# A change to a kernel

A Trainium2 kernel in Tile. Each change is traced through the code before it is run; then its result is given, and at the end why.

## The inputs

The reference program's inputs, by name, type and shape:

~~~text
L0_attn_x: float32 [8, 512, 512]
L0_attn_W_in: float32 [2048, 512]
L0_attn_conv_w: float32 [1024, 1, 4]
L0_attn_conv_b: float32 [1024]
L0_attn_W_x: float32 [33, 1024]
L0_attn_A_log: float32 [1024, 16]
L0_attn_dt_bias: float32 [1024]
L0_attn_out_W: float32 [512, 1024]
L0_attn_D: float32 [1024]
L0_ffn_ln1_w: float32 [512]
L0_ffn_ln2_w: float32 [512]
L0_ffn_Wq: float32 [512, 512]
L0_ffn_Wk: float32 [512, 512]
L0_ffn_Wv: float32 [512, 512]
L0_ffn_Wo: float32 [512, 512]
L0_ffn_A: float32 [512, 16]
L0_ffn_B: float32 [16, 2048]
L0_ffn_W_in_base: float32 [2048, 512]
L0_ffn_W_up_base: float32 [2048, 512]
L0_ffn_W_down: float32 [512, 2048]
~~~

## The kernel

This version passes the check below.

~~~python
import math
from contextlib import ExitStack
import concourse.bass as bass
import concourse.tile as tile
from concourse import mybir
from concourse._compat import with_exitstack
from concourse.bass import ts
from concourse.masks import make_identity
F32 = mybir.dt.float32
AF = mybir.ActivationFunctionType
ALU = mybir.AluOpType
AX = mybir.AxisListType
PSUM = bass.MemoryType.PSUM
DRAM = bass.MemoryType.DRAM
P = 128
NB = 8
S = 512
DM = 512
KT = DM // P
TT = S // P
DI = 1024
ND = DI // P
NS = 16
NH = 16
HD = DM // NH
HG = NH * HD // P
NF = 2048 // P
R = 16
LN_EPS = 1e-5
RMS_EPS = 1e-6
MOD_SCALE = 0.1
MASKED = -1e30
QD = 32
@with_exitstack
def mamba_gated_ffn_kernel(
    ctx: ExitStack,
    tc: tile.TileContext,
    x: bass.AP,
    w_in: bass.AP,
    conv_w: bass.AP,
    conv_b: bass.AP,
    w_x: bass.AP,
    a_log: bass.AP,
    dt_bias: bass.AP,
    out_w: bass.AP,
    d_skip: bass.AP,
    ln1_w: bass.AP,
    ln2_w: bass.AP,
    w_q: bass.AP,
    w_k: bass.AP,
    w_v: bass.AP,
    w_o: bass.AP,
    lora_a: bass.AP,
    lora_b: bass.AP,
    w_ffn: bass.AP,
    out: bass.AP,
):
    nc = tc.nc
    const = ctx.enter_context(tc.tile_pool(name="const", bufs=1))
    dram = ctx.enter_context(tc.tile_pool(name="scratch", bufs=1, space=DRAM))
    scr_x = [dram.tile([P, 2 * KT, S], F32, tag=f"scr_x{b}", name=f"scr_x{b}") for b in range(NB)]
    scr_m = [dram.tile([R, S], F32, tag=f"scr_m{b}", name=f"scr_m{b}") for b in range(NB)]
    scr_p = [dram.tile([2 * NS + 1, S], F32, tag=f"scr_p{b}", name=f"scr_p{b}") for b in range(NB)]
    scr_c = [dram.tile([DI, S], F32, tag=f"scr_c{b}", name=f"scr_c{b}") for b in range(NB)]
    scr_a = dram.tile([NS, DI], F32, tag="scr_a", name="scr_a")
    ident = const.tile([P, P], F32, tag="ident", name="ident")
    make_identity(nc, ident)
    stats = const.tile([P, NB, TT, 2], F32, tag="stats", name="stats")
    with ExitStack() as c1:
        wp = c1.enter_context(tc.tile_pool(name="a_w", bufs=1))
        row = c1.enter_context(tc.tile_pool(name="a_row", bufs=8))
        big = c1.enter_context(tc.tile_pool(name="a_big", bufs=2))
        sm = c1.enter_context(tc.tile_pool(name="a_small", bufs=4))
        pp = c1.enter_context(tc.tile_pool(name="a_p", bufs=8))
        ps_s = c1.enter_context(tc.tile_pool(name="a_ps_s", bufs=2, space=PSUM))
        ps_mm = c1.enter_context(tc.tile_pool(name="a_ps_mm", bufs=2, space=PSUM))
        ps_o = c1.enter_context(tc.tile_pool(name="a_ps_o", bufs=1, space=PSUM))
        xts = {}
        def load_x(b):
            xts[b] = []
            for tt in range(TT):
                xt = row.tile([P, DM], F32, tag="xt", name=f"xt_{b}_{tt}")
                nc.sync.dma_start(xt, x[b, ts(tt, P), :])
                xts[b].append(xt)
        load_x(0)
        ln1 = wp.tile([P, KT], F32, tag="ln1", name="ln1")
        nc.gpsimd.dma_start(ln1, ln1_w)
        ln2 = wp.tile([P, KT], F32, tag="ln2", name="ln2")
        nc.gpsimd.dma_start(ln2, ln2_w)
        a_sb = wp.tile([P, KT, R], F32, tag="a_sb", name="a_sb")
        nc.gpsimd.dma_start(a_sb, lora_a)
        wq = wp.tile([P, HG, KT, P], F32, tag="wq", name="wq")
        wk = wp.tile([P, HG, KT, P], F32, tag="wk", name="wk")
        wv = wp.tile([P, KT, DM], F32, tag="wv", name="wv")
        wo = wp.tile([P, KT, DM], F32, tag="wo", name="wo")
        nc.sync.dma_start(wv, w_v)
        nc.sync.dma_start(wq, w_q)
        nc.sync.dma_start(wk, w_k)
        nc.sync.dma_start(wo, w_o)
        eps_ln = wp.tile([P, 1], F32, tag="eps_ln", name="eps_ln")
        nc.vector.memset(eps_ln, LN_EPS)
        eps_rms = wp.tile([P, 1], F32, tag="eps_rms", name="eps_rms")
        nc.vector.memset(eps_rms, RMS_EPS)
        mask = wp.tile([P, P], F32, tag="mask", name="mask")
        nc.gpsimd.memset(mask, 0.0)
        nc.gpsimd.affine_select(
            out=mask, in_=mask, pattern=[[-1, P]], compare_op=ALU.is_ge,
            fill=MASKED, base=0, channel_multiplier=1,
        )
        woa = wp.tile([P, HG, R], F32, tag="woa", name="woa")
        for hg in range(HG):
            ps = ps_mm.tile([P, 512], F32, tag="mm", name=f"ps_woa_{hg}")
            for jt in range(KT):
                nc.tensor.matmul(
                    ps[:, :R], lhsT=wo[:, jt, ts(hg, P)], rhs=a_sb[:, jt, :],
                    start=(jt == 0), stop=(jt == KT - 1),
                )
            nc.vector.tensor_copy(woa[:, hg, :], ps[:, :R])
        scale = 1.0 / math.sqrt(HD)
        xhT, x1 = {}, {}
        norm, vals, qks, mods, outs = {}, {}, {}, {}, {}
        def normalise(b):
            xt = xts.pop(b)
            mv = sm.tile([P, TT, 2], F32, tag="mv", name=f"mv_{b}")
            for tt in range(TT):
                st = sm.tile([P, nc.vector.BN_STATS_DIM], F32, tag="bn", name=f"bn_{b}_{tt}")
                nc.vector.bn_stats(out=st, in_=xt[tt])
                nc.vector.bn_aggr(out=mv[:, tt, :], in_=st)
            sd = sm.tile([P, TT], F32, tag="sd", name=f"sd_{b}")
            nc.scalar.activation(sd, mv[:, :, 1], AF.Sqrt, bias=eps_ln)
            nc.vector.tensor_copy(stats[:, b, :, 0], mv[:, :, 0])
            nc.vector.reciprocal(stats[:, b, :, 1], sd)
            rstd = stats[:, b, :, 1]
            v2 = sm.tile([P, TT], F32, tag="v2", name=f"v2_{b}")
            nc.vector.tensor_tensor(v2, mv[:, :, 1], rstd, ALU.mult)
            nc.vector.tensor_tensor(v2, v2, rstd, ALU.mult)
            sd2 = sm.tile([P, TT], F32, tag="sd2", name=f"sd2_{b}")
            nc.scalar.activation(sd2, v2, AF.Sqrt, bias=eps_rms)
            rs2 = sm.tile([P, TT], F32, tag="rs2", name=f"rs2_{b}")
            nc.vector.reciprocal(rs2, sd2)
            norm[b] = []
            for tt in range(TT):
                n = row.tile([P, DM], F32, tag="xn", name=f"xn_{b}_{tt}", bufs=5)
                nc.vector.tensor_scalar(
                    n, xt[tt], stats[:, b, tt, 0:1], stats[:, b, tt, 1:2],
                    ALU.subtract, ALU.mult,
                )
                h = row.tile([P, DM], F32, tag="xh", name=f"xh_{b}_{tt}", bufs=5)
                nc.scalar.activation(h, n, AF.Copy, scale=rs2[:, tt : tt + 1])
                norm[b].append((n, h))
            xhT[b] = big.tile([P, 2 * KT, S], F32, tag="xnhT", name=f"xnhT_{b}")
            x1[b] = big.tile([P, KT, S], F32, tag="x1T", name=f"x1T_{b}")
            vals[b] = big.tile([P, TT, DM], F32, tag="v_sb", name=f"v_{b}")
        def turn(b, kt):
            ps = ps_mm.tile([P, 512], F32, tag="mm", name=f"ps_xn_{b}_{kt}")
            for tt in range(TT):
                nc.tensor.transpose(ps[:, ts(tt, P)], norm[b][tt][0][:, ts(kt, P)], ident)
            nc.vector.tensor_copy(xhT[b][:, kt, :], ps)
            ps = ps_mm.tile([P, 512], F32, tag="mm", name=f"ps_xh_{b}_{kt}")
            for tt in range(TT):
                nc.tensor.transpose(ps[:, ts(tt, P)], norm[b][tt][1][:, ts(kt, P)], ident)
            nc.scalar.activation(x1[b][:, kt, :], ps, AF.Copy, scale=ln1[:, kt : kt + 1])
            nc.vector.tensor_scalar(
                xhT[b][:, KT + kt, :], ps, ln2[:, kt : kt + 1], None, ALU.mult
            )
            if kt == KT - 1:
                nc.gpsimd.dma_start(scr_x[b], xhT[b])
        def values(b, tt):
            ps = ps_mm.tile([P, 512], F32, tag="mm", name=f"ps_v_{b}_{tt}")
            for kt in range(KT):
                nc.tensor.matmul(
                    ps, lhsT=x1[b][:, kt, ts(tt, P)], rhs=wv[:, kt, :],
                    start=(kt == 0), stop=(kt == KT - 1),
                )
            nc.scalar.copy(vals[b][:, tt, :], ps)
        def query_key(b, hg, w, nm):
            ps = ps_mm.tile([P, 512], F32, tag="mm", name=f"ps_{nm}_{b}_{hg}")
            for kt in range(KT):
                nc.tensor.matmul(
                    ps, lhsT=w[:, hg, kt, :], rhs=x1[b][:, kt, :],
                    start=(kt == 0), stop=(kt == KT - 1),
                )
            t = pp.tile([P, S], F32, tag=nm, name=f"{nm}_{b}_{hg}", bufs=2)
            if nm == "q":
                nc.scalar.copy(t, ps)
            else:
                nc.vector.tensor_copy(t, ps)
            qks[b, hg, nm] = t
        def probabilities(b, hg, qt, i):
            qT, kT = qks[b, hg, "q"], qks[b, hg, "k"]
            w = (qt + 1) * P
            at = f"{b}_{hg}_{qt}_{i}"
            sc = ps_s.tile([P, 2, 512], F32, tag="s", name=f"s_{at}")
            for n in range(2):
                h = 2 * i + n
                nc.tensor.matmul(
                    sc[:, n, :w], lhsT=qT[ts(h, HD), ts(qt, P)], rhs=kT[ts(h, HD), :w],
                    start=True, stop=True,
                )
            nc.vector.tensor_tensor(
                sc[:, :, qt * P : w], sc[:, :, qt * P : w],
                mask.unsqueeze(1).to_broadcast([P, 2, P]), ALU.add,
            )
            mx = sm.tile([P, 2], F32, tag="mx", name=f"mx_{at}")
            nc.vector.reduce_max(mx, sc[:, :, :w], axis=AX.X)
            nc.vector.tensor_scalar(mx, mx, -scale, None, ALU.mult)
            den = sm.tile([P, 2], F32, tag="den", name=f"den_{at}")
            pr = pp.tile([P, 2, S], F32, tag="p", name=f"p_{at}", bufs=4)
            for n in range(2):
                nc.scalar.activation(
                    pr[:, n, :w], sc[:, n, :w], AF.Exp, bias=mx[:, n : n + 1],
                    scale=scale, accum_out=den[:, n : n + 1],
                )
            nc.vector.reciprocal(den, den)
            for n in range(2):
                nc.vector.tensor_scalar(
                    pr[:, n, :w], pr[:, n, :w], den[:, n : n + 1], None, ALU.mult
                )
            return pr
        def attend(b, hg, qt, i, pr):
            w = (qt + 1) * P
            at = f"{b}_{hg}_{qt}_{i}"
            if (b, hg) not in outs:
                outs[b, hg] = ps_o.tile([P, S], F32, tag="o", name=f"o_ps_{b}_{hg}")
            o_ps = outs[b, hg]
            pts = []
            for n in range(2):
                ps = ps_mm.tile([P, 512], F32, tag="mm", name=f"ps_pt_{at}_{n}")
                for kt in range(qt + 1):
                    nc.tensor.transpose(ps[:, ts(kt, P)], pr[:, n, ts(kt, P)], ident)
                pt = pp.tile([P, S], F32, tag="pt", name=f"pt_{at}_{n}", bufs=6)
                if n == 0:
                    nc.scalar.copy(pt[:, :w], ps[:, :w])
                else:
                    nc.vector.tensor_copy(pt[:, :w], ps[:, :w])
                pts.append(pt)
            for kt in range(qt + 1):
                for n in range(2):
                    h = 2 * i + n
                    nc.tensor.matmul(
                        o_ps[ts(h, HD), ts(qt, P)],
                        lhsT=vals[b][:, kt, hg * P + h * HD : hg * P + (h + 1) * HD],
                        rhs=pts[n][:, ts(kt, P)],
                        start=(kt == 0), stop=(kt == qt),
                    )
            if (qt, i) != (TT - 1, 1):
                return
            if hg == 0:
                mods[b] = ps_o.tile([R, S], F32, tag="mod", name=f"mod_ps_{b}")
            o_sb = pp.tile([P, S], F32, tag="o_sb", name=f"o_{b}_{hg}", bufs=2)
            nc.scalar.copy(o_sb, o_ps)
            nc.tensor.matmul(
                mods[b], lhsT=woa[:, hg, :], rhs=o_sb, start=(hg == 0), stop=(hg == HG - 1)
            )
            if hg == HG - 1:
                modulation(b)
        def modulation(b):
            ha = ps_mm.tile([P, 512], F32, tag="mm", name=f"ps_ha_{b}")
            for kt in range(KT):
                nc.tensor.matmul(
                    ha[:R, :], lhsT=a_sb[:, kt, :], rhs=xhT[b][:, KT + kt, :],
                    start=(kt == 0), stop=(kt == KT - 1),
                )
            th = pp.tile([R, S], F32, tag="mod_t", name=f"mod_t_{b}", bufs=2)
            nc.scalar.activation(th, mods[b], AF.Tanh)
            nc.vector.scalar_tensor_tensor(th, th, MOD_SCALE, ha[:R, :], ALU.mult, ALU.mult)
            nc.gpsimd.dma_start(scr_m[b], th)
        def prepare(b):
            return (
                [lambda: normalise(b)]
                + [lambda kt=kt: turn(b, kt) for kt in range(KT)]
                + [lambda tt=tt: values(b, tt) for tt in range(TT)]
            )
        def project(b, hg):
            query_key(b, hg, wq, "q")
            query_key(b, hg, wk, "k")
        for part in prepare(0):
            part()
        project(0, 0)
        last = None
        for b in range(NB):
            if b + 1 < NB:
                load_x(b + 1)
                parts = prepare(b + 1)
            else:
                parts = []
            for hg in range(HG):
                for qt in range(TT):
                    for i in range(2):
                        pr = probabilities(b, hg, qt, i)
                        if last is not None:
                            attend(*last)
                        last = (b, hg, qt, i, pr)
                        if hg > 0 and parts:
                            parts.pop(0)()
                        if (qt, i) == (2, 0):
                            if hg + 1 < HG:
                                project(b, hg + 1)
                            elif b + 1 < NB:
                                project(b + 1, 0)
        attend(*last)
    wp = ctx.enter_context(tc.tile_pool(name="w", bufs=1))
    wst = ctx.enter_context(tc.tile_pool(name="wst", bufs=2))
    act = ctx.enter_context(tc.tile_pool(name="act", bufs=2))
    xcp = ctx.enter_context(tc.tile_pool(name="xcp", bufs=2 * ND))
    mp = ctx.enter_context(tc.tile_pool(name="mp", bufs=NF))
    scan = ctx.enter_context(tc.tile_pool(name="scan", bufs=9))
    tmp = ctx.enter_context(tc.tile_pool(name="tmp", bufs=2))
    ps_mm = ctx.enter_context(tc.tile_pool(name="ps_mm", bufs=4, space=PSUM))
    ps_y = ctx.enter_context(tc.tile_pool(name="ps_y", bufs=1, space=PSUM))
    ps_a = ctx.enter_context(tc.tile_pool(name="ps_a", bufs=1, space=PSUM))
    def const_tile(shape, name, src):
        t = wp.tile(shape, F32, tag=name, name=name)
        nc.sync.dma_start(t, src)
        return t
    xnt, ht = {}, {}
    def load_xn(b):
        xnt[b] = act.tile([P, KT, S], F32, tag="xnt", name=f"xnt_{b}")
        nc.sync.dma_start(xnt[b], scr_x[b][:, :KT, :])
    def load_h(b):
        ht[b] = act.tile([P, KT, S], F32, tag="ht", name=f"ht_{b}", bufs=1)
        nc.sync.dma_start(ht[b], scr_x[b][:, KT:, :])
        modh[b] = act.tile([2 * QD, S], F32, tag="modh", name=f"modh_{b}", bufs=1)
        for i in range(2):
            nc.sync.dma_start(modh[b][i * QD : i * QD + R, :], scr_m[b])
    xc, gates, mlp, modh, spread, ys = {}, {}, {}, {}, {}, {}
    load_xn(0)
    cw = const_tile([P, ND, 4], "cw", conv_w)
    cb = const_tile([P, ND], "cb", conv_b)
    dsk = const_tile([P, ND], "dsk", d_skip)
    al = scan.tile([P, ND, NS], F32, tag="x", name="al")
    nc.sync.dma_start(al, a_log)
    alt = scan.tile([NS, ND, P], F32, tag="x", name="alt")
    for h in range(2):
        ps = ps_mm.tile([P, 512], F32, tag="mm", name=f"ps_al_{h}")
        for d in range(4):
            nc.tensor.transpose(ps[:NS, ts(d, P)], al[:, 4 * h + d, :], ident)
        nc.vector.tensor_copy(
            alt[:, 4 * h : 4 * h + 4, :], ps[:NS, :].rearrange("n (d p) -> n d p", d=4)
        )
    nc.sync.dma_start(scr_a, alt.rearrange("n d p -> n (d p)"))
    an = wp.tile([P, ND * 4, 4], F32, tag="an", name="an")
    for n in range(NS):
        nc.sync.dma_start(
            an[n * 8 : n * 8 + 8], scr_a[n].rearrange("(g c i) -> c g i", c=8, i=4)
        )
    dtb = const_tile([P, ND], "dtb", dt_bias)
    wx = const_tile([P, ND, 2 * NS + 1], "wx", w_x)
    lob = wp.tile([2 * QD, NF // 2, P], F32, tag="lob", name="lob")
    for i in range(2):
        nc.sync.dma_start(
            lob[i * QD : i * QD + R], lora_b.rearrange("r (f i c) -> i r f c", i=2, c=P)[i]
        )
    nc.vector.tensor_scalar(cw, cw, 0.5, None, ALU.mult)
    nc.vector.tensor_scalar(cb, cb, 0.5, None, ALU.mult)
    nc.scalar.activation(an, an, AF.Exp)
    nc.vector.tensor_scalar(an, an, -1.0, None, ALU.mult)
    ones = wp.tile([P, P], F32, tag="ones", name="ones")
    nc.vector.memset(ones, 1.0)
    dts = wp.tile([P, 1], F32, tag="dts", name="dts")
    nc.vector.reduce_sum(dts, dtb, axis=AX.X)
    ps = ps_mm.tile([P, 512], F32, tag="mm", name="ps_dtb")
    nc.tensor.matmul(ps[:, 0:1], lhsT=ones, rhs=dts, start=True, stop=True)
    mb = wp.tile([P, 1], F32, tag="mb", name="mb")
    nc.vector.tensor_scalar(mb, ps[:, 0:1], 1.0 / DI, None, ALU.mult)
    sel = wp.tile([P, 4, QD], F32, tag="sel", name="sel")
    for i in range(4):
        w = scan.tile([P, NS, QD], F32, tag="x", name=f"sel_{i}")
        nc.gpsimd.memset(w, 0.0)
        nc.gpsimd.affine_select(
            out=w, in_=w, pattern=[[-QD, NS], [-1, QD]], compare_op=ALU.not_equal,
            fill=1.0, base=i, channel_multiplier=4,
        )
        nc.vector.reduce_sum(sel[:, i, :], w.rearrange("p n m -> p m n"), axis=AX.X)
    decay = ps_a.tile([P, 2, S], F32, tag="decay", name="decay")
    nc.vector.memset(decay[:, :, 0:1], 0.0)
    dtb_ps = ps_a.tile([P, S], F32, tag="dtb_ps", name="dtb_ps")
    def in_proj(b, c):
        w = loaded.pop(("win", b, c))
        ps = ps_mm.tile([P, 512], F32, tag="mm", name=f"ps_in_{b}_{c}")
        for kt in range(KT):
            nc.tensor.matmul(
                ps, lhsT=w[:, kt, :], rhs=xnt[b][:, kt, :], start=(kt == 0), stop=(kt == KT - 1)
            )
        return ps
    loaded = {}
    def load_win(b, c):
        w = wst.tile([P, KT, P], F32, tag="win", name=f"win_{b}_{c}", bufs=3)
        nc.sync.dma_start(w, w_in[c])
        loaded["win", b, c] = w
    def load_gu(b, f):
        w = wst.tile([P, 2, KT, P], F32, tag="wgu", name=f"wgu_{b}_{f}", bufs=3)
        nc.sync.dma_start(w, w_ffn[f][:, :2])
        loaded["wgu", b, f] = w
    def load_down(b, m, q):
        w = wst.tile([P, NF // 4, P], F32, tag="wd", name=f"wd_{b}_{m}_{q}", bufs=5)
        nc.sync.dma_start(w, w_ffn[ts(q, NF // 4), :, 2, m, :].rearrange("f p c -> p f c"))
        loaded["wd", b, m, q] = w
    def load_out(b, m):
        w = wst.tile([P, ND, P], F32, tag="wout", name=f"wout_{b}_{m}", bufs=2)
        nc.sync.dma_start(w, out_w[:, :, ts(m, P)])
        loaded["wout", b, m] = w
    def conv_in(b, d):
        st = {}
        def taps():
            ps = st["ps"]
            acc = st["acc"]
            for k in (2, 1, 0):
                sh = 3 - k
                nc.vector.scalar_tensor_tensor(
                    acc[:, sh:], ps[:, : S - sh], cw[:, d, k : k + 1], acc[:, sh:],
                    ALU.mult, ALU.add,
                )
            nc.scalar.activation(ps, acc, AF.Tanh)
        def silu():
            t = xcp.tile([P, S], F32, tag="xc", name=f"xc_{b}_{d}")
            nc.vector.scalar_tensor_tensor(t, st["ps"], 1.0, st["acc"], ALU.add, ALU.mult)
            xc[b, d] = t
        def store():
            nc.sync.dma_start(scr_c[b][ts(d, P), :], xc[b, d])
        def run():
            ps = in_proj(b, d)
            acc = tmp.tile([P, S], F32, tag="conv", name=f"conv_{b}_{d}")
            nc.scalar.activation(acc, ps, AF.Identity, bias=cb[:, d : d + 1], scale=cw[:, d, 3:4])
            st.update(ps=ps, acc=acc)
            return [(1, taps), (2, silu), (4, store)]
        return [(4, [("win", lambda: load_win(b, d))], run)]
    def z_gate(b, d):
        st = {}
        def gate():
            t = tmp.tile([P, S], F32, tag="z", name=f"z_{b}_{d}")
            nc.vector.scalar_tensor_tensor(t, st["th"], 1.0, st["ps"], ALU.add, ALU.mult)
            gates[b, d] = t
        def run():
            ps = in_proj(b, ND + d)
            th = tmp.tile([P, S], F32, tag="th", name=f"zth_{b}_{d}", bufs=3)
            nc.scalar.activation(th, ps, AF.Tanh, scale=0.5)
            st.update(ps=ps, th=th)
            return [(1, gate)]
        return [(4, [("win", lambda: load_win(b, ND + d))], run)]
    def gate_up(b, fp):
        st = {}
        def product(i, which):
            w = loaded["wgu", b, 2 * fp + i]
            ps = ps_mm.tile([P, 512], F32, tag="mm", name=f"ps_gu_{b}_{fp}_{i}_{which}")
            for kt in range(KT):
                nc.tensor.matmul(
                    ps, lhsT=w[:, which, kt, :], rhs=ht[b][:, kt, :],
                    start=(kt == 0), stop=(which == 1 and kt == KT - 1),
                )
            st[i, which] = ps
            return []
        def modulated():
            for i in range(2):
                nc.tensor.matmul(
                    st[i, 0], lhsT=lob[i * QD : i * QD + R, fp, :],
                    rhs=modh[b][i * QD : i * QD + R, :], start=False, stop=True,
                )
            for i in range(2):
                th = tmp.tile([P, S], F32, tag="th", name=f"gth_{b}_{fp}_{i}", bufs=3)
                nc.scalar.activation(th, st[i, 0], AF.Tanh, scale=0.5)
                st["th", i] = th
            return [(1, lambda: gate(0)), (1, lambda: gate(1))]
        def gate(i):
            m = mp.tile([P, S], F32, tag="m", name=f"m_{b}_{2 * fp + i}")
            nc.vector.scalar_tensor_tensor(m, st["th", i], 1.0, st[i, 0], ALU.add, ALU.mult)
            mlp[b, 2 * fp + i] = m
        def up(i):
            m = mlp[b, 2 * fp + i]
            nc.vector.scalar_tensor_tensor(m, m, 0.5, st[i, 1], ALU.mult, ALU.mult)
        def second(i):
            product(i, 1)
            loaded.pop(("wgu", b, 2 * fp + i))
            return [(2, lambda: up(i))]
        return [
            (4, [("wgu", lambda: load_gu(b, 2 * fp))], lambda: product(0, 0)),
            (4, [("wgu", lambda: load_gu(b, 2 * fp + 1))], lambda: product(1, 0)),
            (1, [], modulated),
            (4, [], lambda: second(0)),
            (4, [], lambda: second(1)),
        ]
    def finish(b, m):
        st = {}
        def down(q):
            if q == 0:
                st["acc"] = ps_mm.tile([P, 512], F32, tag="mm", name=f"ps_acc_{b}_{m}")
            w = loaded.pop(("wd", b, m, q))
            for j in range(NF // 4):
                f = q * (NF // 4) + j
                nc.tensor.matmul(
                    st["acc"], lhsT=w[:, j, :], rhs=mlp[b, f], start=(f == 0), stop=(f == NF - 1)
                )
            return [(1, residual)] if q == 3 else []
        def residual():
            f = tmp.tile([P, S], F32, tag="f", name=f"f_{b}_{m}")
            nc.vector.tensor_tensor(f, st["acc"], xnt[b][:, m, :], ALU.add)
            nc.scalar.activation(st["acc"], f, AF.Tanh, scale=0.5)
            st["f"] = f
        def out_proj(q):
            if q == 0:
                st["ps"] = ps_mm.tile([P, 512], F32, tag="mm", name=f"ps_out_{b}_{m}")
            w = loaded["wout", b, m]
            for d in range(4 * q, 4 * q + 4):
                nc.tensor.matmul(
                    st["ps"], lhsT=w[:, d, :], rhs=xc[b, d], start=(d == 0), stop=(d == ND - 1)
                )
            if q == 1:
                loaded.pop(("wout", b, m))
                return [(1, product), (3, turn), (5, add), (7, store)]
            return []
        def product():
            f = st["f"]
            nc.vector.scalar_tensor_tensor(f, st["acc"], 1.0, f, ALU.add, ALU.mult)
            nc.vector.scalar_tensor_tensor(f, f, 0.5, st["ps"], ALU.mult, ALU.mult)
            xt = tmp.tile([P, TT, P], F32, tag="xt", name=f"fx_{b}_{m}")
            nc.sync.dma_start(xt, x[b, :, ts(m, P)].rearrange("(t p) c -> p t c", p=P))
            st["xt"] = xt
        def turn():
            ps = ps_mm.tile([P, 512], F32, tag="mm", name=f"ps_turn_{b}_{m}")
            for tt in range(TT):
                nc.tensor.transpose(ps[:, ts(tt, P)], st["f"][:, ts(tt, P)], ident)
            st["pt"] = ps
        def add():
            xt = st["xt"]
            nc.vector.tensor_tensor(
                xt, st["pt"].rearrange("p (t c) -> p t c", t=TT), xt, ALU.add
            )
        def store():
            nc.sync.dma_start(out[b, :, ts(m, P)].rearrange("(t p) c -> p t c", p=P), st["xt"])
        return [
            (4, [("wd", lambda q=q: load_down(b, m, q))], lambda q=q: down(q)) for q in range(4)
        ] + [
            (4, [("wout", lambda: load_out(b, m))], lambda: out_proj(0)),
            (5, [], lambda: out_proj(1)),
        ]
    def step_size(b):
        st = {}
        W = 2 * NS + 1
        def project(tt):
            if tt == 0:
                st["ps"] = ps_mm.tile([P, 512], F32, tag="mm", name=f"ps_p_{b}")
            for d in range(ND):
                nc.tensor.matmul(
                    st["ps"][:, tt * W : (tt + 1) * W], lhsT=xc[b, d][:, ts(tt, P)],
                    rhs=wx[:, d, :], start=(d == 0), stop=(d == ND - 1),
                )
            return [(1, softplus)] if tt == TT - 1 else []
        def softplus():
            ps = st["ps"][:, : TT * W].rearrange("p (t w) -> p t w", t=TT)
            s = tmp.tile([P, 5, TT], F32, tag="sp", name=f"sp_{b}")
            v, ee, ww, ln, dd = (s[:, i, :] for i in range(5))
            p = tmp.tile([P, TT, W], F32, tag="p", name=f"p_{b}")
            nc.vector.tensor_scalar(v, ps[:, :, W - 1], mb, None, ALU.add)
            nc.scalar.activation(ww, v, AF.Abs)
            nc.scalar.activation(ee, ww, AF.Exp, scale=-1.0)
            nc.vector.tensor_scalar(ww, ee, 1.0, None, ALU.add)
            nc.scalar.activation(ln, ww, AF.Ln)
            nc.vector.tensor_scalar(dd, ww, 1.0, None, ALU.subtract)
            nc.vector.tensor_scalar(ww, dd, 0.0, None, ALU.is_equal)
            nc.vector.tensor_tensor(ln, ln, ww, ALU.add)
            nc.vector.tensor_tensor(dd, dd, ww, ALU.add)
            nc.vector.reciprocal(dd, dd)
            nc.vector.tensor_tensor(ln, ln, dd, ALU.mult)
            nc.vector.tensor_tensor(ln, ln, ee, ALU.mult)
            nc.vector.scalar_tensor_tensor(p[:, :, W - 1], v, 0.0, ln, ALU.max, ALU.add)
            nc.vector.tensor_tensor(
                p[:, :, :NS], ps[:, :, :NS],
                p[:, :, W - 1 : W].to_broadcast([P, TT, NS]), ALU.mult,
            )
            nc.vector.tensor_copy(p[:, :, NS : 2 * NS], ps[:, :, NS : 2 * NS])
            st["p"] = p
        def turn():
            ps = ps_mm.tile([P, 512], F32, tag="mm", name=f"ps_pt_{b}")
            for tt in range(TT):
                nc.tensor.transpose(ps[:W, ts(tt, P)], st["p"][:, tt, :], ident)
            pt = tmp.tile([W, S], F32, tag="pt", name=f"pt_{b}", bufs=1)
            nc.scalar.copy(pt, ps[:W, :])
            nc.sync.dma_start(scr_p[b], pt)
            sb = act.tile([P, S], F32, tag="bb", name=f"bb_{b}")
            nc.sync.dma_start(sb, rows(b, 0))
            sc = act.tile([P, S], F32, tag="cc", name=f"cc_{b}")
            nc.sync.dma_start(sc, rows(b, NS))
            sd = act.tile([P, S], F32, tag="dt", name=f"dt_{b}")
            nc.sync.dma_start(sd, scr_p[b][2 * NS, :].partition_broadcast(P))
            spread[b] = (sb, sc, sd)
            return []
        parts = [(2, [], lambda tt=tt: project(tt)) for tt in range(TT)]
        return parts, [(1, [], turn)]
    def rows(b, at):
        r = scr_p[b][at : at + NS, :]
        return r.unsqueeze(1).to_broadcast([NS, P // NS, S])
    STEPS = ND * 8
    TOTAL = NB * STEPS
    xs = {}
    def place(k):
        b, r = divmod(k, STEPS)
        cbk, r = divmod(r, 8)
        ip, j = divmod(r, 4)
        return b, cbk, j, 2 * ip
    def load_scan(k):
        if k >= TOTAL:
            return
        b, cbk, j, i0 = place(k)
        t = scan.tile([P, 2, S], F32, tag="x", name=f"x_{k}")
        r = scr_c[b][cbk * P + j * QD : cbk * P + (j + 1) * QD, :]
        r = r.rearrange("(c i) t -> c (i t)", i=4)[:, i0 * S : (i0 + 2) * S]
        nc.sync.dma_start(t, r.partition_broadcast(NS))
        xs[k] = t
    def decays(k):
        if k >= TOTAL:
            return
        b, cbk, j, i0 = place(k)
        for n in range(2):
            g = cbk * NS + j * 4 + i0 + n
            nc.scalar.activation(
                decay[:, n, 1:], spread[b][2][:, 1:], AF.Exp, scale=an[:, g // 4, g % 4 : g % 4 + 1]
            )
    def inputs(k):
        if k >= TOTAL:
            return
        b = place(k)[0]
        t = xs[k]
        if k % 2 == 0:
            if k % STEPS == 0:
                nc.scalar.copy(dtb_ps, spread[b][0])
            nc.vector.tensor_tensor(t, t, dtb_ps.unsqueeze(1).to_broadcast([P, 2, S]), ALU.mult)
        else:
            nc.gpsimd.tensor_tensor(
                t, t, spread[b][0].unsqueeze(1).to_broadcast([P, 2, S]), ALU.mult
            )
    def scan_step(k):
        t = xs[k].rearrange("p i t -> p (i t)")
        nc.vector.tensor_tensor_scan(
            t, decay.rearrange("p i t -> p (i t)"), t, 0.0, ALU.mult, ALU.add
        )
    def outputs(k):
        b = place(k)[0]
        t = xs[k]
        nc.gpsimd.tensor_tensor(
            t, t, spread[b][1].unsqueeze(1).to_broadcast([P, 2, S]), ALU.mult
        )
    def sum_states(k):
        b, cbk, _, i0 = place(k)
        if i0 == 0:
            ys[b, cbk] = ps_y.tile([P, S], F32, tag="y", name=f"y_{b}_{cbk}")
        y = ys[b, cbk]
        for n in range(2):
            for j in range(4):
                nc.tensor.matmul(
                    y[ts(j, QD), :], lhsT=sel[:, i0 + n, :], rhs=xs[k - 3 + j][:, n, :],
                    start=(i0 + n == 0), stop=(i0 + n == 3),
                )
        for j in range(4):
            xs.pop(k - 3 + j)
        return [(1, lambda: finish_y(b, cbk))] if i0 == 2 else []
    def finish_y(b, d):
        t, y = xc[b, d], ys.pop((b, d))
        nc.vector.scalar_tensor_tensor(y, t, dsk[:, d : d + 1], y, ALU.mult, ALU.add)
        nc.vector.scalar_tensor_tensor(t, y, 0.5, gates.pop((b, d)), ALU.mult, ALU.mult)
    def batch_parts(b):
        first = []
        if b > 0:
            for m in range(KT):
                first += finish(b - 1, m)
        pairs = [gate_up(b, fp) for fp in range(NF // 2)]
        convs, sizes = [], ([], [])
        if b + 1 < NB:
            convs = [conv_in(b + 1, d) for d in range(ND)]
            sizes = step_size(b + 1)
        rest = list(pairs[0])
        if b + 1 < NB:
            rest.insert(0, (0, [("xn", lambda: load_xn(b + 1))], lambda: []))
        for i in range(1, NF // 2):
            for _ in range(2 if i in (2, 4, 5) else 1):
                if convs:
                    rest += convs.pop(0)
            rest += pairs[i]
            if b + 1 < NB and i == NF // 2 - 3:
                rest += sizes[0]
            if b + 1 < NB and i == NF // 2 - 2:
                rest += sizes[1]
        if b + 1 < NB:
            rest.append((0, [("h", lambda: load_h(b + 1))], lambda: []))
        parts = first + rest
        total = sum(p[0] for p in parts) + 4 * ND
        done, out_, z = 0, [], 0
        for p in parts:
            while z < ND and done >= total * (8 * z) / STEPS:
                out_ += z_gate(b, z)
                done += 4
                z += 1
            out_.append(p)
            done += p[0]
        while z < ND:
            out_ += z_gate(b, z)
            z += 1
        return out_
    queue = []
    limits = {"win": 3, "wgu": 3, "wd": 5, "wout": 2, "xn": 1, "h": 1}
    held = {}
    state = {"load": 0, "run": 0, "chunk": 0}
    later = {}
    def prefetch():
        while state["load"] < min(len(queue), state["run"] + 8):
            for kind, fn in queue[state["load"]][1]:
                if kind == "xn" or kind == "h":
                    if state["load"] > state["run"]:
                        return
                elif sum(held.values()) >= 0 and held.get(kind, 0) >= limits[kind] - 1:
                    return
                held[kind] = held.get(kind, 0) + 1
                fn()
            state["load"] += 1
    def run_part():
        prefetch()
        units, loads, fn = queue[state["run"]]
        state["run"] += 1
        for kind, _ in loads:
            held[kind] -= 1
        for delay, f in fn() or []:
            later.setdefault(state["chunk"] + delay, []).append(f)
        prefetch()
        return units
    def next_chunk():
        state["chunk"] += 1
        for f in later.pop(state["chunk"], []):
            f()
    def flush():
        while later:
            next_chunk()
    for d in range(ND):
        queue.extend(conv_in(0, d))
    sizes = step_size(0)
    while state["run"] < len(queue):
        run_part()
        next_chunk()
    load_h(0)
    flush()
    queue.extend(sizes[0])
    while state["run"] < len(queue):
        run_part()
    flush()
    queue.extend(sizes[1])
    run_part()
    for k in range(6):
        load_scan(k)
    inputs(0)
    inputs(1)
    decays(0)
    bursts = {}
    for b in range(NB):
        n0 = len(queue)
        queue.extend(batch_parts(b))
        total = sum(p[0] for p in queue[n0:])
        done = 0
        for s in range(STEPS):
            k = b * STEPS + s
            for c in range(2):
                next_chunk()
                if c == 0 and k in bursts:
                    for delay, f in sum_states(bursts.pop(k)):
                        later.setdefault(state["chunk"] + delay, []).append(f)
                while state["run"] < len(queue) and done < total * (2 * s + c + 1) / (2 * STEPS):
                    done += run_part()
                if c == 0:
                    load_scan(k + 6)
                    scan_step(k)
                    decays(k + 1)
                    outputs(k)
                    if k % 4 == 3:
                        bursts[k + 2] = k
            inputs(k + 2)
    while bursts:
        k = min(bursts)
        next_chunk()
        for delay, f in sum_states(bursts.pop(k)):
            later.setdefault(state["chunk"] + delay, []).append(f)
        next_chunk()
    flush()
    for m in range(KT):
        queue.extend(finish(NB - 1, m))
    while state["run"] < len(queue):
        run_part()
        next_chunk()
    flush()
def _laid_out(inputs):
    import numpy as np
    a = {k: np.asarray(v) for k, v in inputs.items()}
    def chunks(w):
        return w.reshape(-1, P, w.shape[1] // P, P).transpose(0, 3, 2, 1)
    def inner(w):
        w = w.reshape(w.shape[0] // P, P, *w.shape[1:])
        return w.transpose(1, 0, *range(2, w.ndim))
    down = a["L0_ffn_W_down"].T.reshape(NF, P, 1, KT, P)
    gate = chunks(a["L0_ffn_W_in_base"])[:, :, None]
    up = chunks(a["L0_ffn_W_up_base"])[:, :, None]
    laid = {
        "x": a["L0_attn_x"],
        "w_in": chunks(a["L0_attn_W_in"]),
        "conv_w": inner(a["L0_attn_conv_w"][:, 0, :]),
        "conv_b": inner(a["L0_attn_conv_b"]),
        "w_x": inner(a["L0_attn_W_x"].T),
        "a_log": inner(a["L0_attn_A_log"]),
        "dt_bias": inner(a["L0_attn_dt_bias"]),
        "out_w": inner(a["L0_attn_out_W"].T),
        "d_skip": inner(a["L0_attn_D"]),
        "ln1_w": inner(a["L0_ffn_ln1_w"]),
        "ln2_w": inner(a["L0_ffn_ln2_w"]),
        "w_q": chunks(a["L0_ffn_Wq"]).transpose(1, 0, 2, 3),
        "w_k": chunks(a["L0_ffn_Wk"]).transpose(1, 0, 2, 3),
        "w_v": inner(a["L0_ffn_Wv"].T),
        "w_o": inner(a["L0_ffn_Wo"]),
        "lora_a": inner(a["L0_ffn_A"]),
        "lora_b": a["L0_ffn_B"],
        "w_ffn": np.concatenate([gate, up, down], axis=2),
    }
    return {k: np.ascontiguousarray(v) for k, v in laid.items()}
def kernel(**inputs):
    import concourse.bacc as bacc
    from concourse.bass_utils import run_bass_kernel_spmd
    nc = bacc.Bacc("TRN2", target_bir_lowering=False, num_devices=1)
    arrays, args = {}, []
    for name, a in _laid_out(inputs).items():
        arrays[f"in_{name}"] = a
        args.append(
            nc.dram_tensor(f"in_{name}", a.shape, mybir.dt.from_np(a.dtype), kind="ExternalInput").ap()
        )
    out = nc.dram_tensor("out_0", (NB, S, DM), F32, kind="ExternalOutput").ap()
    with tile.TileContext(nc) as tc:
        mamba_gated_ffn_kernel(tc, *args, out)
    r = run_bass_kernel_spmd(nc, [arrays], core_ids=[0])
    return r.results[0]["out_0"]
~~~

## The check

Each version is built for the chip and then run in the instruction-level simulator with its race detector on. The run must end, and the outputs must be finite and agree with the reference within bounds. A version can fail by a data race, a semaphore race, a deadlock, NaN or inf, wrong values, a read of memory that it has not written, or a refusal by the build. The simulator fills memory that was never written with NaN and refuses most reads of bytes that still belong to an earlier tile. Tile gives a tile its slot at its first write; tiles of one tag take their slots in the order in which the code first writes them, while other ready work may be reordered; a deadlock over slots is found when the kernel is built.

## Change 1, to the kernel above

~~~diff
--- before.py
+++ after.py
@@ -309,6 +309,7 @@
     ps_mm = ctx.enter_context(tc.tile_pool(name="ps_mm", bufs=4, space=PSUM))
     ps_y = ctx.enter_context(tc.tile_pool(name="ps_y", bufs=1, space=PSUM))
     ps_a = ctx.enter_context(tc.tile_pool(name="ps_a", bufs=1, space=PSUM))
+    ctx.enter_context(tc.manual_schedule())
     def const_tile(shape, name, src):
         t = wp.tile(shape, F32, tag=name, name=name)
         nc.sync.dma_start(t, src)
~~~

### Trace

1. The diff has one hunk. After the phase-two pools, `ctx.enter_context(tc.manual_schedule())` is entered and stays open until the kernel function returns. It adds no tile, bank, tag, index or semaphore and changes no operand. It touches every phase-two instruction, because by its name it makes the written order the issue order. The attention phase lies outside it.

2. Space: `ps_mm` 4 banks, `ps_y` 1, `decay` 2, `dtb_ps` 1, total 8, as before. SBUF is unchanged.

3. Question: does any tag need a slot whose release is written later than the new tile's first write? In `mm`, a conv bank lives 2 chunks, a gate pair until one chunk after `modulated`, and an up product 2 chunks. For a middle batch the units are 100 + 136 + 32 + 9 + 32 = 309 over 128 chunks, or 2.41 per chunk. A four-unit part therefore starts at most once in a chunk. During a pair, A and B plus one z bank and one trailing bank make 4. During `finish`, `acc`, `ps_out` or `ps_turn`, and z make 3. This tag fits in written order.

4. Tags `th` (3), `z` (2), `conv` (2): `modulated` takes two `th` tiles and a z part a third, with gates one chunk later. Gate tile d is read near step 8d+9 and tile d+2 is written near 8d+16. Conv tile 0 is last read at chunk 2 before tile 2 is written. These close.

5. Tag `wgu`, bufs=3: `run_part` executes `held[kind] -= 1` at the first product, yet the tile is read again in `second`. After `product(1, 0)`, A and B are alive and the prefetch may have written loads of A' and B', the fourth tile. B' needs A's slot, last read in `second(0)`, written later. On separate queues PE can still reach `second(0)`, whose inputs were loaded earlier, so this place alone need not close a cycle. It does require that a later-written release be reached first.

6. Tag `x` in `scan`, bufs=9: `load_scan(k + 6)` runs at step k. For k0 = 3, `bursts[k + 2] = k` puts `sum_states(3)` at step 5, and that is the last read of tiles 0..3. Loads 0..5 precede the loop. Step 0 writes 6, step 1 writes 7, step 2 writes 8: nine tiles. Step 3 writes `load_scan(9)`, the tenth, while 0..3 are still to be read at step 5. Step 4 writes tile 10, the eleventh. Under a scheduler free to move ready work, other loads can pass this DMA. In written order the sync queue stops at tile 9 until PE reaches `sum_states(3)`.

7. Does PE always reach that burst without a later sync load? Between step k0 after its load and step k0+2 there are three chunks of parts. In mid-batch `wd` is held four ahead and `win` two ahead, and three chunks start about two parts, so weights are usually queued earlier.

8. The batch boundary differs. Take k0 = 63. At step 63, `load_scan(69)` needs the slot of one of tiles 60..63, released by `sum_states(63)` at step 65. At step 64, `queue.extend(batch_parts(1))` is executed only then, so no load of batch 1's parts was written before. Its first part is `z_gate(1, 0)`, since `done >= 0` holds for z = 0. In the first chunk of step 64, `run_part` calls `prefetch`, writing `load_win(1, 8)` on `nc.sync`, behind `load_scan(69)`. `in_proj` then writes PE matmuls reading that tile. `sum_states(63)` follows them on PE, at step 65.

9. The ring is: sync holds `load_scan(69)` for a slot; the slot waits for PE's `sum_states(63)`; PE in written order stands at `in_proj(1, 8)`; that waits for `win_1_8`, behind `load_scan(69)` on sync. Nothing in it depends on timing. If the written order is taken as one global sequence, the stop comes sooner, at the tenth `x` tile or the fourth `wgu` tile.

10. Operand legality and values are untouched, and Tile still places the waits, so a race or stale read has no new source. The slot cycle ranks first, certain on every run if the context fixes program order, and such a cycle is found at build. The remaining doubt is how strictly the context fixes that order. The forecast is a deadlock.

Verdict before the run: it deadlocks (chance of passing: 12 in 100).

### Result

The version deadlocked.

~~~text
DeadlockException: Deadlock detected!
Tile x_69_11031 (needed by I-11032, InstDMACopy from kernel.py::608) is waiting for a slot of tag 'x' of pool 'scan' (bufs=9); all of that tag's slots are held by x_60_10867, x_61_10889, x_62_10904, x_63_10926, x_64_10950, x_65_10962, x_66_10974, x_67_10996, x_68_11012.
If the tiles on a line above must be live at the same time, raise bufs= for their tag or give some of them another tag.
  line 830, in kernel: with tile.TileContext(nc) as tc:
~~~

## Trying a fix

Steps 6, 8 and 9 found it: `x_69` waits while `x_60` to `x_68` hold all 9 slots of tag `x`. The load distance must be 4, needing no extra space. Step 5's early `wgu` load is the same slip; its limit is lowered too.

~~~diff
--- before.py
+++ after.py
@@ -698,5 +698,5 @@
         return out_
     queue = []
-    limits = {"win": 3, "wgu": 3, "wd": 5, "wout": 2, "xn": 1, "h": 1}
+    limits = {"win": 3, "wgu": 2, "wd": 5, "wout": 2, "xn": 1, "h": 1}
     held = {}
     state = {"load": 0, "run": 0, "chunk": 0}
@@ -744,5 +744,5 @@
     queue.extend(sizes[1])
     run_part()
-    for k in range(6):
+    for k in range(4):
         load_scan(k)
     inputs(0)
@@ -765,5 +765,5 @@
                     done += run_part()
                 if c == 0:
-                    load_scan(k + 6)
+                    load_scan(k + 4)
                     scan_step(k)
                     decays(k + 1)
~~~

At step 64 tiles 60 to 68 fill nine slots; tile 69 is written at step 65, after `sum_states(63)`. `inputs(k + 2)` still finds its tile. With one unread `wgu` load held, at most three tiles live before `second` frees the old pair. SBUF and PSUM totals stay unchanged. The remaining risk is a cycle in tag `mm` or `th` in batches 1 to 7, which the first stop hid. A pass is likely. Chance of passing: 84 in 100.

The patched version passed the check.

The run confirms that the patched version passes the check; it was not run on a chip. The patch cures the slot cycle for the check and keeps `manual_schedule`, giving up two steps of `x` look-ahead and one early `wgu` load. "The load distance must be 4" is too strong: 4 is the largest that fits nine slots with the burst at k + 2. The `wgu` hunk was not tested alone, so its need is unproven.

## Why change 1 failed

Code and result together point to this reading: `tc.manual_schedule()` keeps each engine's written order, so a load written before the release of its slot also holds every later load on its queue. The weight load's place in the ring is likely, since the message names only the waiting load and the holders. Before the change, other ready work, such as that weight load, could be reordered past the waiting load.

On a chip. The build stops while the instructions are being ordered, so no program exists and nothing reaches a chip.

The trace in hindsight. Steps 8 and 9 decided it. Step 9's conditional reading, one global written sequence, is settled against: x_9, written at step 3 before the burst at step 5, would have stopped first, yet the build got as far as x_69. The doubt in step 10 about strictness is settled to the extent that the order is strict enough to block x_69. The early fourth tile of `wgu` in step 5 did not stop the build in batch 0; the patched version no longer writes it. How `manual_schedule` orders work was a guess from its name.

To carry over. When a kernel is switched to written order, compare for each tag the look-ahead of its loads with the written place of the last read that frees the slot. Where the load comes first, check whether anything the freeing engine needs is queued behind it, above all at batch boundaries where prefetch restarts.
